# A change to a kernel

A Trainium2 kernel in raw Bass. Each change is traced through the code before it is run; then its result is given, and at the end why.

## The inputs

From the reference program:

~~~python
kernel_name = 'mk_perceiver_d2_seqx_r4_5978d6'
~~~

The reference program's inputs, by name, type and shape:

~~~text
x: float32 [2, 256, 256]
ctx_1024: float32 [2, 4096, 256]
fside_1x1xSxS2_0: float32 [1, 1, 256, 4096]
L0_xattn_Wq: float32 [256, 512]
L0_xattn_Wk: float32 [256, 512]
L0_xattn_Wv: float32 [256, 512]
L0_xattn_Wo: float32 [512, 256]
L0_xattn_bo: float32 [256]
L0_attn_Wq: float32 [256, 256]
L0_attn_Wk: float32 [256, 256]
L0_attn_Wv: float32 [256, 256]
L0_attn_Wb: float32 [256, 4]
L0_attn_Wgamma: float32 [256, 4]
L0_attn_rot_logit: float32 [4]
L0_attn_conv_q: float32 [256, 4]
L0_attn_conv_k: float32 [256, 4]
L0_attn_conv_v: float32 [256, 4]
L0_attn_o_norm_w: float32 [64]
L0_attn_Wo: float32 [256, 256]
L0_attn_frac_conv_w: float32 [4, 256, 2]
L0_attn_frac_gate_w: float32 [256, 1]
L0_attn_frac_gate_b: float32 [1]
L0_attn_mixer_norm_w: float32 [256]
L0_ffn_router_W: float32 [256, 15]
L0_ffn_router_b: float32 [15]
L0_ffn_sW1: float32 [256, 256]
L0_ffn_sb1: float32 [256]
L0_ffn_sW2: float32 [256, 256]
L0_ffn_sb2: float32 [256]
L0_ffn_eW1: float32 [15, 256, 256]
L0_ffn_eb1: float32 [15, 256]
L0_ffn_eW2: float32 [15, 256, 256]
L0_ffn_eb2: float32 [15, 256]
L1_xattn_Wq: float32 [1024, 256]
L1_xattn_Wk: float32 [1024, 256]
L1_xattn_Wv: float32 [1024, 256]
L1_xattn_Wp: float32 [256, 1024]
L1_attn_wq: float32 [256, 256]
L1_attn_bq: float32 [256]
L1_attn_wk: float32 [256, 256]
L1_attn_bk: float32 [256]
L1_attn_wv: float32 [256, 256]
L1_attn_bv: float32 [256]
L1_attn_wo: float32 [256, 256]
L1_attn_bo: float32 [256]
L1_ffn_wf: float32 [256, 256]
L1_ffn_uf: float32 [256, 256]
L1_ffn_bf: float32 [256]
L1_ffn_wi: float32 [256, 256]
L1_ffn_ui: float32 [256, 256]
L1_ffn_bi: float32 [256]
L1_ffn_wc: float32 [256, 256]
L1_ffn_uc: float32 [256, 256]
L1_ffn_bc: float32 [256]
L1_ffn_wo: float32 [256, 256]
L1_ffn_uo: float32 [256, 256]
L1_ffn_bo: float32 [256]
L1_ffn_in_c: float32 [256]
~~~

## The kernel

This version passes the check below. Parts that the changes do not touch are left out, as marked.

~~~python
from contextlib import ExitStack
import numpy as np
import concourse.bass as bass
from concourse import mybir
F32 = mybir.dt.float32
F32R = mybir.dt.float32r
I32 = mybir.dt.int32
ALU = mybir.AluOpType
ACT = mybir.ActivationFunctionType
AX = mybir.AxisListType
P = 128
FREE = 1
B, S, D, S2 = 2, 256, 256, 4096
T = B * S // P
DC = D // P
LN_EPS = 1e-5
class Core:
    def __init__(self, nc, stack):
        self.nc, self.stack = nc, stack
        self.ps = stack.enter_context(nc.psum_tensor("ps", [P, 8, 512], F32))
        self.X = self.sb("X", [P, T, D])
        self.XN = self.sb("XN", [P, T, D])
        self.XNT = self.sb("XNT", [P, DC, T * P])
        self.ident = self.sb("ident", [P, P])
        self.ones = self.sb("ones", [P, P])
# ... lines 26 to 35 left out
        self.CT, self.W, self.BIAS = None, None, None
# ... lines 37 to 39 left out
    def sb(self, name, shape, dtype=F32):
        return self.stack.enter_context(self.nc.sbuf_tensor(name, shape, dtype))
    def sem(self, name):
        return self.stack.enter_context(self.nc.semaphore(name))
def start(nc, c, a):
    cleared = c.sem("ident_cleared")
    with nc.Block() as block:
        @block.sync
        def _(sync):
            load_weights(c, sync, a["wqkv0"], 0)
            load_context(c, sync, a["ctx_t"], 0, range(1))
            sync.dma_start(c.X[:, :, :], a["x"].rearrange("b (u p) d -> p (b u) d", p=P)).then_inc(c.x_in, 16)
            load_context(c, sync, a["ctx_t"], 0, range(1, CONTEXT_CHUNKS))
        @block.vector
        def _(dve):
            dve.memset(c.ones[:, :], 1.0)
# ... lines 56 to 62 left out
def norm_vector_moments(c, dve, k):
    if k == 0:
        dve.wait_ge(c.x_in, 16)
    for t in range(T):
        dve.bn_stats(c.stats[:, t, :], c.X[:, t, :]).then_inc(c.ln_part, 1)
# ... lines 68 to 73 left out
def norm_vector_rows(c, dve, k):
    dve.wait_ge(c.ln_std, k + 1)
    dve.reciprocal(c.inverse[:, :], c.deviation[:, :]).then_inc(c.ln_inv, 1)
    dve.wait_ge(c.ln_inv, k + 1)
    for t in range(T):
        dve.tensor_scalar(c.XN[:, t, :], c.X[:, t, :], c.moments[:, t, 0:1], c.inverse[:, t:t + 1],
                          ALU.subtract, ALU.mult).then_inc(c.ln_rows, 1)
def norm_vector_turned(c, dve, k, bank=0):
    dve.wait_ge(c.ln_turned, k + 1)
    dve.tensor_copy(c.XNT[:, :, :], c.ps[:, bank:bank + DC, :]).then_inc(c.ln_ready, 1)
def norm_tensor(c, pe, k, bank=0):
    for t in range(T):
        pe.wait_ge(c.ln_rows, T * k + t + 1)
        for j in range(DC):
            last = pe.transpose(c.ps[:, bank + j, t * P:(t + 1) * P], c.XN[:, t, j * P:(j + 1) * P], c.ident[:, :])
    last.then_inc(c.ln_turned, 1)
CONTEXT_CHUNKS = 4
def load_weights(c, queue, wqkv, pair):
    queue.dma_start(c.W[:, :, :, :], wqkv[bass.ds(pair, 1), :, :, :, :].rearrange(
# ... lines 93 to 105 left out
def cross_attention(nc, c, k, tag, wqkv, w_out, b_out, ctx_t, biased, heads, scale):
    PAIRS, HD = heads // 2, 64
    START = c.iterations
    END = START + B * PAIRS
    SWITCH = START + PAIRS - 2
    c.iterations, batches_before, loads_before = END, c.batches, c.loads
    c.batches += B
    c.loads += END - START - 1
    stage_loads = 16 * (batches_before // B + 1)
    NG = 8
    KG = S2 // NG
# ... lines 117 to 122 stand in the diff
            return stack.enter_context(nc.sbuf_tensor(f"{tag}_{name}", shape, dtype))
        def sem(name):
            if name not in c.attention:
                c.attention[name] = c.sem(f"cross_{name}")
            return c.attention[name]
        WO = sb("w_out", [P, 2, D])
        QS = sb("queries", [P, S])
        KT = sb("keys", [P, S2])
        VS = sb("values", [P, 2 * NP, P])
        E = sb("scores", [P, NP, HQ, 2, P])
        SUM = sb("sums", [P, HQ, 2, P])
# ... lines 134 to 145 stand in the diff
        piece_done, piece_kept = sem("piece_done"), sem("piece_kept")
        q_done, q_kept = sem("q_done"), sem("q_kept")
        scores_done, scores_kept = sem("scores_done"), sem("scores_kept")
# ... lines 149 to 156 stand in the diff
            return p // PAIRS - START // PAIRS
        def pieces_of(m):
            return V_PIECES if isinstance(m, int) and m == END - 2 else PIECES
        def piece_count(m, piece):
            return NP * m + 24 + pieces_of(m).index(piece) + 1
        def keys_count(p, g):
            if isinstance(p, int) and p == START:
                return NP * START + g + 1
# ... lines 165 to 167 left out
        def loaded(p, sem_of):
            if isinstance(p, int) and p == START:
                return weights_in, stage_loads
            return sem_of, 16 * (p - START + loads_before)
        def scores_bank(kp):
            return c.ps[:, 2 * (kp % 2):2 * (kp % 2) + 2, :].rearrange("p a n -> p (a n)")
        def both(view):
            return view.rearrange("p a b n -> p (a b n)")
        with nc.Block() as block:
            @block.sync
            def _(sync):
                def weights(p, what, sem_of):
                    sync.dma_start(W[:, what, :, :], wqkv[bass.ds((p - START) % PAIRS, 1), :, what, :, :].rearrange(
                        "o p j n -> p (o j) n")).then_inc(sem_of, 16)
                def load(m):
                    if not (isinstance(m, int) and m == START - 1):
                        if not (isinstance(m, int) and m == START):
                            sync.wait_ge(projected, m)
                        sync.dma_start(WO[:, :, :], w_out[bass.ds((m - START) % PAIRS, 1), :, :, :].rearrange(
                            "o p a n -> p (o a) n")).then_inc(w_out_in, 16)
                    if not (isinstance(m, int) and m >= END - 2):
                        sync.wait_ge(q_done, m + 2)
                        weights(m + 2, 0, wq_in)
                        sync.wait_ge(piece_done, keys_count(m + 1, NG - 1))
                        weights(m + 2, 1, wk_in)
                    if not (isinstance(m, int) and (m == START - 1 or m == END - 1)):
                        sync.wait_ge(piece_done, values_count(m, NG - 1))
                        weights(m + 1, 2, wv_in)
                load(START - 1)
                load(START)
                with sync.Fori(START + 1, SWITCH) as m:
# ... lines 199 to 202 left out
                    load_context(c, sync, ctx_t, 1, [j])
                with sync.Fori(SWITCH + 1, END - 2) as m:
                    load(m)
                load(END - 2)
# ... lines 207 to 226 stand in the diff
                    if g == 0:
                        pe.wait_ge(*loaded(p, wk_in))
                    if g % 2 == 0:
                        pe.wait_ge(context_in[g // 2], 16 * (batches_before + row(p)) + 16)
                    for i in range(DC):
                        last = pe.matmul(c.ps[:, bank, :], W[:, 1, i, :], CT[:, i, g * KG:(g + 1) * KG],
                                         start=(i == 0), stop=(i == DC - 1))
                    last.then_inc(piece_done, 1)
                def values(p, g):
                    if g == 0:
                        pe.wait_ge(*loaded(p, wv_in))
                    for n in range(KG // P):
                        for i in range(DC):
                            last = pe.matmul(c.ps[:, PIECE, n * P:(n + 1) * P],
                                             CT[:, i, g * KG + n * P:g * KG + (n + 1) * P], W[:, 2, i, :],
                                             start=(i == 0), stop=(i == DC - 1))
                    last.then_inc(piece_done, 1)
                def piece(m, which):
                    if which not in pieces_of(m):
                        return
                    kind, g = which
                    pe.wait_ge(piece_kept, piece_count(m, which) - 1)
                    if kind == "V":
                        values(m + 1, g)
                    else:
                        keys(m + 2, g, PIECE)
                def queries(p):
                    pe.wait_ge(*loaded(p, wq_in))
                    for i in range(DC):
                        last = pe.matmul(c.ps[:, QUERIES, 0:S], W[:, 0, i, :], c.XNT[:, i, bass.ds(row(p) * S, S)],
                                         start=(i == 0), stop=(i == DC - 1))
                    last.then_inc(q_done, 1)
                def scores(p, kp):
                    first = isinstance(p, int) and p == START
                    if kp % 2 == 0:
                        pe.wait_ge(piece_kept, keys_count(p, kp // 2))
                    if kp == 0:
                        pe.wait_ge(q_kept, p + 1)
                        if not first:
# ... lines 266 to 272 stand in the diff
                        at = (2 * kp + n) * P
                        for h in range(2):
                            half = slice(h * HD, (h + 1) * HD)
                            out = c.ps[:, 2 * (kp % 2) + h, :].rearrange("p (t n j) -> p t n j", t=2, n=2)[:, :, n, :]
                            last = pe.matmul(out, KT[half, at:at + P], QS[half, :].rearrange("p (t j) -> p t j", t=2),
                                             start=True, stop=True)
                    last.then_inc(scores_done, 1)
                def weigh(m, g):
                    pe.wait_ge(piece_kept, values_count(m, g))
                    if g == 0 and not (isinstance(m, int) and m == START):
                        pe.wait_ge(o_kept, m)
                    for kp in (2 * g, 2 * g + 1):
                        pe.wait_ge(exp_done, NP * m + kp + 1)
                        for h in range(2):
                            for n in range(2):
                                last = pe.matmul(c.ps[n * HD:(n + 1) * HD, OUT, h * S:(h + 1) * S],
                                                 VS[:, 2 * kp + n, h * HD:(h + 1) * HD], E[:, kp, 2 * h:2 * h + 2, n, :],
                                                 start=(kp == 0 and h == 0), stop=(kp == NP - 1),
# ... lines 291 to 302 stand in the diff
                        last = pe.transpose(c.ps[:, TURNED_PEAKS, n * P:(n + 1) * P], PEAK[:, n, :], c.ident[:, :])
                    last.then_inc(peaks_turned, 1)
                def spread_peaks(p):
                    pe.wait_ge(peaks_placed, p + 1)
                    pe.matmul(c.ps[:, LOWER, :], c.ones[:, :], DIAG[:, :, :].rearrange("p a n -> p (a n)"),
                              start=True, stop=True).then_inc(peaks_spread, 1)
                def project(m):
                    pe.wait_ge(w_out_in, 16 * m + 16)
# ... lines 311 to 319 stand in the diff
                        if attending:
                            weigh(m, g)
                        if scoring:
                            if g in BEFORE_SCORES:
                                piece(m, BEFORE_SCORES[g])
                            scores(m + 1, 2 * g)
                            scores(m + 1, 2 * g + 1)
                            piece(m, AFTER_SCORES[g])
# ... lines 328 to 334 stand in the diff
                        piece(m, ("K", 5))
                        spread_peaks(m + 1)
                    if attending:
                        project(m)
                    if more_keys:
                        piece(m, ("K", 6))
                        queries(m + 2)
                        piece(m, ("K", 7))
                def first_keys(g):
                    if g >= 4:
                        pe.wait_ge(piece_kept, NP * START + g - 3)
                    keys(START, g, PIECE + g % 4)
                def turn_bias(kp):
# ... lines 348 to 351 left out
                    for n in range(2):
                        for qt in range(2):
                            at = (2 * kp + n) * P
                            last = pe.transpose(c.ps[:, kp % 3, (2 * qt + n) * P:(2 * qt + n + 1) * P],
                                                BIAS[:, qt, at:at + P], c.ident[:, :])
                    last.then_inc(bias_turned, 1)
                first_keys(0)
                first_keys(1)
                norm_tensor(c, pe, k, bank=0)
                if b_out is not None:
                    pe.wait_ge(rest_in, 16)
                    pe.matmul(c.ps[:, 2, 0:D], c.ones[0:1, 0:P], bo[0:1, :], start=True, stop=True).then_inc(b_done, 1)
                pe.wait_ge(c.ln_ready, k + 1)
                queries(START)
                for g in range(2, NG):
                    first_keys(g)
                    if biased:
                        for kp in range(3 * (g - 2), min(3 * (g - 1), NP)):
                            turn_bias(kp)
                if b_out is not None:
                    pe.wait_ge(b_added, T)
# ... lines 373 to 379 stand in the diff
            @block.scalar
            def _(act):
                def keys_out(count, g, bank):
                    act.wait_ge(piece_done, count)
                    act.activation(KT[:, g * KG:(g + 1) * KG], c.ps[:, bank, :], ACT.Copy).then_inc(piece_kept, 1)
                def piece_out(m, which):
# ... lines 386 to 388 left out
                    count = piece_count(m, which)
                    if kind == "K":
                        keys_out(count, g, PIECE)
                    else:
                        act.wait_ge(piece_done, count)
                        act.activation(VS[:, 4 * g:4 * g + 4, :].rearrange("p a n -> p (a n)"), c.ps[:, PIECE, :],
                                       ACT.Copy).then_inc(piece_kept, 1)
                def queries_out(p):
                    act.wait_ge(q_done, p + 1)
                    act.activation(QS[:, :], c.ps[:, QUERIES, 0:S], ACT.Copy, scale=scale).then_inc(q_kept, 1)
                def scores_out(p, kp, attending):
                    act.wait_ge(scores_done, NP * p + kp + 1)
                    if attending:
# ... lines 402 to 410 stand in the diff
                            if g in BEFORE_SCORES:
                                piece_out(m, BEFORE_SCORES[g])
# ... lines 413 to 418 stand in the diff
                            exponential(m, 2 * g + AHEAD + 1)
                    if scoring:
                        piece_out(m, ("V", 6))
# ... lines 422 to 429 stand in the diff
                        exponential(m + 1, 2)
                        exponential(m + 1, 3)
                if b_out is not None:
                    act.dma_start(bo[:, :], b_out.rearrange("(o n) -> o n", o=1)).then_inc(rest_in, 16)
                norm_scalar(c, act, k)
                act.wait_ge(c.ln_std, k + 1)
                keys_out(NP * START + 1, 0, PIECE)
                keys_out(NP * START + 2, 1, PIECE + 1)
                queries_out(START)
# ... lines 439 to 445 stand in the diff
            @block.vector
            def _(dve):
                def scores_out(p, kp, attending):
                    dve.wait_ge(scores_done, NP * p + kp + 1)
                    if attending:
                        dve.wait_ge(summed, NP * (p - 1) + max(kp, 1))
                    dve.tensor_tensor(E[:, kp, :, :, :].rearrange("p (h t) n j -> p h t (n j)", h=2),
                                      scores_bank(kp).rearrange("p (h t n) -> p h t n", h=2, t=2),
                                      BIAS[:, :, kp * 2 * P:(kp + 1) * 2 * P].unsqueeze(1).to_broadcast([P, 2, 2, 2 * P]),
                                      ALU.add).then_inc(scores_kept, 1)
                def peak(p, kp, n):
                    if n == 0:
                        dve.wait_ge(scores_kept, NP * p + kp + 1)
                    highest = c.ps[:, PEAKS, :].rearrange("p (a j) -> p a j", a=HQ)
                    if kp == 0 and n == 0:
                        ins = dve.tensor_copy(highest, E[:, kp, :, n, :])
                    else:
                        dve.wait_ge(peaked, 2 * NP * p + 2 * kp + n)
                        to = PEAK[:, :, :] if kp == NP - 1 and n == 1 else highest
# ... lines 465 to 478 stand in the diff
                                      AX.X, ALU.max, negate=True).then_inc(peaks_found, 1)
                def place_peaks(p):
                    dve.wait_ge(peaks_found, p + 1)
# ... lines 482 to 495 stand in the diff
                            peak(m + 1, kp - 1, 0)
                        if scoring and biased:
                            scores_out(m + 1, kp, attending)
                            if kp > 0:
                                peak(m + 1, kp - 1, 1)
                        if attending and kp + AHEAD < NP:
                            lower(m, kp + AHEAD)
                        if scoring and not biased and kp > 0:
                            peak(m + 1, kp - 1, 1)
# ... lines 505 to 522 stand in the diff
                if b_out is not None:
                    dve.wait_ge(b_done, 1)
                    for t in range(T):
                        dve.tensor_tensor(c.X[:, t, :], c.X[:, t, :], c.ps[:, 2, 0:D], ALU.add).then_inc(b_added, 1)
                if biased:
                    for kp in range(NP):
                        dve.wait_ge(bias_turned, kp + 1)
                        dve.tensor_copy(BIAS[:, :, kp * 2 * P:(kp + 1) * 2 * P],
                                        c.ps[:, kp % 3, :].rearrange("p (t n) -> p t n", t=2)).then_inc(bias_kept, 1)
                    dve.wait_ge(bias_kept, NP)
                dve.wait_ge(piece_kept, NP * START + NG)
# ... lines 534 to 540 stand in the diff
    def __init__(self, eng, sem):
        self.eng, self.sem, self.n = eng, sem, 0
    def add(self, ins):
        ins.then_inc(self.sem, 1)
        self.n += 1
# ... lines 546 to 550 left out
CH = 32
def chunk_masks():
    r = np.arange(P)
    same = (r[:, None] // CH) == (r[None, :] // CH)
    upper, lower = r[None, :] > r[:, None], r[:, None] > r[None, :]
# ... lines 556 to 558 left out
    masks = [-(same & upper).astype(np.float32), (same & ~lower).astype(np.float32),
# ... lines 560 to 565 left out
def angles():
    inv = (1.0 / 10000.0 ** (np.arange(0, 64, 2, dtype=np.float32) / np.float32(64))).astype(np.float32)
    ang = np.arange(S, dtype=np.float32)[:, None] * inv[None, :]
    both = np.stack([np.sin(ang), np.cos(ang)]).reshape(2, 2, P, 32)
    both = np.broadcast_to(both.transpose(2, 0, 1, 3)[:, :, None, :, None, :], (P, 2, B, 2, 4, 32))
    return np.ascontiguousarray(both.reshape(P, 2, T * 4, 32).astype(np.float32))
def delta_rule(nc, c, k, a):
    H, HD, M = 4, 64, T * 4
    NCH = S // CH
    with ExitStack() as stack:
        def sb(name, shape):
            return stack.enter_context(nc.sbuf_tensor(f"delta_{name}", shape, F32))
        def sem(name):
            return c.sem(f"delta_{name}")
        W = sb("w", [P, 3, DC, D])
        W9 = sb("w9", [P, DC, 9])
        WO = sb("wo", [P, DC, D])
        CW = sb("conv_w", [P, 3, DC, 4])
# ... lines 584 to 592 left out
        Y = sb("convolved", [P, 3, DC, T * P])
# ... lines 594 to 611 left out
        X = sb("inv", [P, M, P])
# ... lines 613 to 619 left out
        OT = sb("o_t", [P, DC, T * P])
# ... lines 621 to 638 left out
        ws_done, ut_done, o_done, o_kept, ku_done, state_done = (
            sem("ws_done"), sem("ut_done"), sem("o_done"), sem("o_kept"), sem("ku_done"), sem("state_done"))
# ... lines 641 to 649 left out
        def gram(kind, t, h):
            at = h // 2 * P
            return c.ps[:, 2 + 2 * kind + h % 2, at:at + P]
# ... lines 653 to 655 left out
        def step_at(n, b, h):
            at = (n % 2) * 2 * B * HD + (2 * b + h // 2) * HD
            return slice(at, at + HD)
        def step_of(bank, row, n, b):
            at = (n % 2) * 2 * B * HD + 2 * b * HD
            return c.ps[row, bank:bank + 2, at:at + 2 * HD].rearrange("p a (u d) -> p u a d", d=HD)
        def by_parity(v):
            return v.rearrange("p (u a) d -> p u a d", a=2)
        with nc.Block() as block:
            @block.sync
            def _(sync):
                for i, (to, what) in enumerate([
                    (W[:, :, :, :], a["delta_w"]), (CW[:, :, :, :], a["delta_conv"]), (W9[:, :, :], a["delta_w9"]),
# ... lines 669 to 678 left out
            def _(pe):
# ... lines 680 to 770 left out
                for n in range(NCH):
                    row = slice(n % 4 * CH, n % 4 * CH + CH)
# ... lines 773 to 787 left out
                    if n >= 2:
                        pe.wait_ge(o_kept, B * (n - 1))
# ... lines 790 to 794 left out
                    for b, h in chains:
                        at = (b * H + h) * HD
# ... lines 797 to 820 left out
            def _(act):
# ... lines 822 to 825 left out
                for s in range(1, 3):
                    act.wait_ge(lin_done, s + 1)
                    for j in range(DC):
                        act.activation(Y[:, s, j, :], c.ps[:, 2 + 2 * s + j, :], ACT.Copy,
                                       scale=CW[:, s, j, 3:4]).then_inc(first_tap, 1)
# ... lines 831 to 835 left out
                for s in range(3):
                    act.wait_ge(convolved, DC * (s + 1))
                    act.activation(Y[:, s, :, :], Y[:, s, :, :], ACT.Silu).then_inc(silu_done, 1)
                act.wait_ge(rows_done, 3)
                act.wait_ge(gates_done, 2)
                for m in range(M):
                    act.activation(U[:, m, :], bank2(6)[:, m * HD:(m + 1) * HD], ACT.Copy,
                                   scale=G9[:, m // H, m % H:m % H + 1]).then_inc(v_ready, 1)
# ... lines 844 to 846 left out
                for s in range(3):
                    act.wait_ge(turned, s + 1)
                    act.activation(CT[:, s, :, :], c.ps[:, 2 + 2 * s:4 + 2 * s, :], ACT.Copy).then_inc(turned_kept, 1)
# ... lines 850 to 854 left out
                act.activation(FRS[:, :, 1], FRS[:, :, 0], ACT.Sqrt, scale=1.0 / D, bias=c.eps[:, 0:1]).then_inc(frac_root, 1)
                act.wait_ge(uw_done, 1)
                act.activation(U[:, :, :].rearrange("p m d -> p (m d)"), bank2(2), ACT.Copy).then_inc(uw_kept, 1)
                act.wait_ge(uw_done, 2)
                act.activation(WT[:, :, :], c.ps[:, 4:6, :], ACT.Copy, scale=-1.0).then_inc(uw_kept, 1)
                for n in range(NCH):
                    row = slice(n % 4 * CH, n % 4 * CH + CH)
                    act.wait_ge(o_done, n + 1)
                    for b in range(B):
                        m = (2 * b + n // 4) * H
                        act.activation(by_parity(O[row, m:m + H, :]), step_of(4, row, n, b), ACT.Copy).then_inc(o_kept, 1)
                act.wait_ge(o_sums, 1)
                act.activation(NS[:, 0, :], NQ[:, 0, :], ACT.Sqrt, scale=1.0 / HD, bias=c.eps[:, 0:1]).then_inc(o_roots, 1)
                act.wait_ge(o_turned, 1)
                act.activation(OT[:, :, :], c.ps[:, 0:DC, :], ACT.Copy).then_inc(o_turned_kept, 1)
# ... lines 870 to 896 left out
            def _(dve):
# ... lines 898 to 978 left out
                for t in range(T):
# ... lines 980 to 984 left out
                    dve.tensor_tensor(by_parity(X[:, mats, :]), src[1], by_parity(mask(2)), ALU.mult).then_inc(grams_kept, 1)
                    dve.wait_ge(grams_kept, 3 * t + 2)
                    dve.tensor_tensor(X[:, mats, :], X[:, mats, :], eye, ALU.add).then_inc(x_kept, 1)
# ... lines 988 to 1018 left out
                for n in range(NCH):
                    row = slice(n % 4 * CH, n % 4 * CH + CH)
                    if n >= 1:
                        dve.wait_ge(ws_done, n)
                        for b in range(B):
                            m = (2 * b + n // 4) * H
                            u = by_parity(U[row, m:m + H, :])
                            dve.tensor_tensor(u, u, step_of(2, row, n, b), ALU.add).then_inc(ut_done, 1)
# ... lines 1027 to 1039 left out
                dve.wait_ge(o_kept, B * NCH)
                st.alone(dve.tensor_tensor(R2[:, :, :], O[:, :, :], O[:, :, :], ALU.mult))
                dve.tensor_reduce(NQ[:, 0, :], R2[:, :, :], AX.X, ALU.add).then_inc(o_sums, 1)
# ... lines 1043 to 1055 left out
def experts(nc, c, k, a):
    N, TOP = 15, 3
    E = N + 1
    with ExitStack() as stack:
        def sb(name, shape, dtype=F32):
            return stack.enter_context(nc.sbuf_tensor(f"moe_{name}", shape, dtype))
        def sem(name):
            return c.sem(f"moe_{name}")
# ... lines 1064 to 1069 left out
        TRI = sb("before", [P, N, N])
# ... lines 1071 to 1076 left out
        CW = sb("weights", [P, T, E])
# ... lines 1078 to 1100 left out
        with nc.Block() as block:
# ... lines 1102 to 1115 left out
            def _(act):
# ... lines 1117 to 1120 left out
                def split_weights(i, layer):
                    raw, parts, _ = WEIGHTS[layer]
                    for s in range(2):
# ... lines 1124 to 1126 left out
                        act.activation(parts[:, s, 0, :, :], raw[:, s, :, :], ACT.Copy).then_inc(w_high, 1)
                split_weights(0, 0)
                act.wait_ge(c.ln_ready, k + 1)
                act.activation(XS[:, 0, :, :], c.XNT[:, :, :], ACT.Copy).then_inc(x_high, 1)
# ... lines 1131 to 1136 left out
                for s in range(2):
# ... lines 1138 to 1141 left out
                    for j in range(DC):
                        act.wait_ge(relu, DC * s + j + 1)
                        act.activation(HS[:, s, 0, j, :], HT[:, s, j, :], ACT.Copy).then_inc(h_high, 1)
                with act.Fori(1, E // 2) as i:
                    split_weights(i, 0)
                    split_weights(i, 1)
                    for s in range(2):
# ... lines 1149 to 1151 left out
                        act.activation(HT[:, s, 0, :], c.ps[:, 2 * s, :], ACT.Relu,
                                       bias=B1[:, bass.ds(i * 2 + s, 1), 0]).then_inc(relu, 1)
                        act.wait_ge(relu, 2 * DC + 2 * i - 2 + s + 1)
                        act.activation(HS[:, s, 0, 0, :], HT[:, s, 0, :], ACT.Copy).then_inc(h_high, 1)
                        act.wait_ge(relu_dve, 2 * i - 2 + s + 1)
                        act.activation(HS[:, s, 0, 1, :], HT[:, s, 1, :], ACT.Copy).then_inc(h_high, 1)
# ... lines 1158 to 1212 left out
            def _(pool):
                pool.memset(CW[:, :, N:E], 1.0).then_inc(cw_ready, 1)
# ... lines 1215 to 1228 left out
            def _(dve):
# ... lines 1230 to 1237 left out
                dve.tensor_reduce(MX[:, :], c.ps[:, 7, 0:T * 16].rearrange("p (t n) -> p t n", n=16)[:, :, 0:N],
                                  AX.X, ALU.max, negate=True).then_inc(maxima, 1)
# ... lines 1240 to 1256 left out
                dve.tensor_copy(CWT[:, :], c.ps[0:E, 0, :]).then_inc(cw_t, 1)
                dve.wait_ge(b2_done, 1)
                for t in range(T):
                    dve.tensor_tensor(c.X[:, t, :], c.X[:, t, :], c.ps[:, 2 + t // 2, t % 2 * D:(t % 2 + 1) * D], ALU.add).then_inc(added, 1)
                def add(i):
                    for s in range(2):
                        dve.wait_ge(y_done[s], i + 1)
                        dve.wait_ge(added, i * (2 * T) + T + s * T)
                        for t in range(T):
                            dve.scalar_tensor_tensor(out=c.X[:, t, :],
                                                     in0=c.ps[:, 4 + 2 * s + t // 2, t % 2 * D:(t % 2 + 1) * D],
                                                     scalar=CW[:, t, bass.ds(i * 2 + s, 1)], in1=c.X[:, t, :],
                                                     op0=ALU.mult, op1=ALU.add).then_inc(added, 1)
# ... lines 1270 to 1282 left out
def quantised_attention(nc, c, k, a):
    HW = 16
    NA = 4 * 2 * HW
    names = ["q", "k", "v", "o"]
    with ExitStack() as stack:
        def sb(name, shape, dt=F32):
            return stack.enter_context(nc.sbuf_tensor(f"quant_{name}", shape, dt))
        def sem(name):
            return c.sem(f"quant_{name}")
        W = sb("w", [P, 4, DC, D])
# ... lines 1293 to 1337 left out
        with nc.Block() as block:
            @block.sync
            def _(sync):
                for i, n in enumerate(names):
                    sync.dma_start(W[:, i, :, :], a[f"L1_attn_w{n}"].rearrange("(j p) n -> p j n", p=P)).then_inc(loads, 16)
# ... lines 1343 to 1348 left out
            def _(act):
                norm_scalar(c, act, k)
                for n in range(4):
                    act.wait_ge(w_turned, n + 1)
                    act.activation(WIT[:, n, :, :].rearrange("p i n -> p (i n)"), psb[:, (2 + n) * 1024:(2 + n) * 1024 + 512],
                                   ACT.Copy).then_inc(w_kept, 1)
                act.wait_ge(v_turned, 1)
                act.activation(VT[:, :, :].rearrange("p t n -> p (t n)"), psb[:, 2 * 1024:3 * 1024], ACT.Copy).then_inc(v_kept, 1)
                act.wait_ge(a_turned, 1)
                act.activation(AIT[:, :, :].rearrange("p j n -> p (j n)"), psb[:, 4 * 1024:5 * 1024], ACT.Copy).then_inc(a_kept, 1)
            @block.tensor
            def _(pe):
                calls = [0]
                def gather(n):
# ... lines 1363 to 1367 left out
                    pe.matmul(c.ps[:, 0, 0:n], c.ones[0:n, 0:P], DG[0:n, 0:n], start=True, stop=True).then_inc(spread, 1)
# ... lines 1369 to 1372 left out
                for n in range(4):
                    pe.wait_ge(w_ready, n + 1)
                    for j in range(DC):
                        for i in range(DC):
                            at = (2 + n) * 1024 + i * D + j * P
# ... lines 1378 to 1389 left out
                for t in range(T):
                    for j in range(DC):
                        at = 2 * 1024 + t * D + j * P
                        last = pe.transpose(psb[:, at:at + P], QI[:, 2, j, t * P:(t + 1) * P], IB[:, :])
                last.then_inc(v_turned, 1)
                for ts in range(4):
                    pe.wait_ge(products, ts + 1)
                    for u in range(2):
                        for j in range(DC):
                            at = (ts * 2 + u) * HW + j * 8
# ... lines 1400 to 1407 left out
                for t in range(T):
                    for j in range(DC):
                        at = 4 * 1024 + j * T * P + t * P
# ... lines 1411 to 1425 left out
            def _(dve):
# ... lines 1427 to 1455 left out
                column(0, c.XNT[:, :, :].rearrange("p j n -> p (j n)")).then_inc(col, 1)
# ... lines 1457 to 1501 left out
                for t in range(2):
                    for s in range(2):
                        dve.tensor_tensor(PRD[:, 2 * t + s, :, :], QI[:, 0, :, t * S:(t + 1) * S],
                                          QI[:, 1, :, s * S:(s + 1) * S], ALU.mult).then_inc(products, 1)
# ... lines 1506 to 1596 left out
def recurrent(nc, c, k, a):
    FG, IG, CG, OG = range(4)
    with ExitStack() as stack:
        def sb(name, shape):
            return stack.enter_context(nc.sbuf_tensor(f"cell_{name}", shape, F32))
        def sem(name):
            return c.sem(f"cell_{name}")
        W = sb("w", [P, 4, DC, D])
# ... lines 1605 to 1609 left out
        H = sb("out", [P, DC, T * P])
        loads, state, sums, gates, kept, new = (sem("loads"), sem("state"), sem("sums"), sem("gates"), sem("kept"),
                                                sem("new"))
        o_sums, o_out, o_turned, added = sem("o_sums"), sem("o_out"), sem("o_turned"), sem("added")
        def bank(gate, j):
            return 2 * gate + 2 + j if gate != OG else j
        with nc.Block() as block:
            @block.sync
            def _(sync):
                sync.dma_start(W[:, :, :, :], a["cell_w"]).then_inc(loads, 16)
# ... lines 1620 to 1622 left out
            def _(pe):
# ... lines 1624 to 1631 left out
                def recur(t):
                    pe.wait_ge(state, t + 1)
                    for gate in (FG, IG, CG):
# ... lines 1635 to 1639 left out
                        last.then_inc(sums, 1)
# ... lines 1641 to 1660 left out
            def _(act):
                norm_scalar(c, act, k)
                act.wait_ge(loads, 16 * 3)
                for t in range(B):
                    for n, gate in enumerate((FG, IG, CG)):
                        act.wait_ge(sums, 3 * t + n + 1)
# ... lines 1667 to 1675 left out
            def _(dve):
# ... lines 1677 to 1680 left out
                dve.tensor_copy(C[:, :, :], BV[:, 4, :].unsqueeze(2).to_broadcast([P, DC, S])).then_inc(state, 1)
# ... lines 1682 to 1689 left out
                for t in range(T):
                    dve.wait_ge(o_turned, t + 1)
                    dve.tensor_tensor(c.X[:, t, :], c.X[:, t, :], c.ps[:, 2 + t, 0:D], ALU.add).then_inc(added, 1)
                dve.wait_ge(added, T)
def finish(nc, c, out):
    stored = c.sem("stored")
    with nc.Block() as block:
        @block.sync
        def _(sync):
            sync.dma_start(out.rearrange("b (u p) d -> p (b u) d", p=P), c.X[:, :, :]).then_inc(stored, 16)
            sync.wait_ge(stored, 16)
def build(nc, a, out, stages=range(6)):
    with ExitStack() as stack:
# ... lines 1703 to 1705 left out
        c.W = first.enter_context(nc.sbuf_tensor("weights", [P, 3, DC, P], F32))
# ... lines 1707 to 1770 left out
~~~

## The check

Each version is built for the chip and then run in the instruction-level simulator with its race detector on. The run must end, and the outputs must be finite and agree with the reference within bounds. A version can fail by a data race, a semaphore race, a deadlock, NaN or inf, wrong values, a read of memory that it has not written, or a refusal by the build. The simulator fills memory that was never written with NaN and refuses most reads of bytes that still belong to an earlier tile. The race detector takes semaphore waits and drains, with what follows from them, as order. Queue order serves between TensorE's matmuls and transposes, except in the row-tile case below; on another engine it does not order a compute instruction's write after an earlier compute instruction's read, whatever the distance. It also counts as data races, when nothing orders them, two engines on one PSUM bank and 32-partition quadrant, reads included; two matmuls from different row tiles of one tiling mode into one bank and quadrant; and two Pool instructions in which different Q7 cores both read or both write the same 16 partitions, the cores being counted from each operand's start partition. A wait on an engine's compute instruction covers its earlier compute instructions. Most reads of SBUF or PSUM bytes last written under another tensor's name are refused, padding included.

## Change 1, to the kernel above

~~~diff
--- before.py
+++ after.py
@@ -117,6 +117,8 @@
     NP = 2 * NG
     HQ = 4
     AHEAD = 4
+    BY_POOL = (5, 7, 9, 11, 13)
+    BY_DVE = [kp for kp in range(NP) if kp not in BY_POOL]
     V_PIECES = [piece for piece in PIECES if piece[0] == "V"]
     with ExitStack() as stack:
         def sb(name, shape, dtype=F32):
@@ -134,12 +136,14 @@
         FOLD = sb("sums_folded", [P, HQ, P])
         PEAK = sb("peaks", [P, HQ, P])
         DIAG = sb("peaks_diagonal", [P, HQ, P])
-        SHARE = sb("shares", [P, HQ * P])
+        LOWERS = sb("lower_by", [P, HQ, P])
+        SHARE = sb("shares", [P, HQ])
         OT = sb("heads_out", [P, HQ * P])
+        Y = sb("projected_shares", [P, 2, 2, D])
         bo = sb("b_out", [1, D])
         CT, W, BIAS = c.CT, c.W, c.BIAS
         PIECE, OUT, PEAKS, LOWER = 4, 5, 6, 7
-        SUMS_SPREAD, TURNED_PEAKS, PROJECTED, QUERIES = 0, 1, 2, 3
+        SUMS, TURNED_PEAKS, QUERIES, PROJECTED = 0, 1, 1, 2
         context_in, weights_in = c.context_in, c.weights_in
         wq_in, wk_in, wv_in, w_out_in = sem("wq_in"), sem("wk_in"), sem("wv_in"), sem("w_out_in")
         rest_in = c.sem(f"{tag}_rest_in") if not biased else c.bias_in
@@ -149,8 +153,10 @@
         peaked, peaks_turned, peaks_found = sem("peaked"), sem("peaks_turned"), sem("peaks_found")
         peaks_placed, peaks_spread = sem("peaks_placed"), sem("peaks_spread")
         lowered, exp_done, summed = sem("lowered"), sem("exp_done"), sem("summed")
-        sums_spread, shares_done = sem("sums_spread"), sem("shares_done")
+        sums_turned, shares_done = sem("sums_turned"), sem("shares_done")
+        lower_kept, lowered_too = sem("lower_kept"), sem("lowered_too")
         weighed, o_kept, projected, x_added = sem("weighed"), sem("o_kept"), sem("projected"), sem("x_added")
+        shared = sem("shared")
         b_done, b_added = sem("b_done"), sem("b_added")
         bias_turned, bias_kept = sem("bias_turned"), sem("bias_kept")
         def row(p):
@@ -207,20 +213,52 @@
                 load(END - 1)
             @block.gpsimd
             def _(pool):
-                def sums(m):
-                    for kp in range(1, NP):
-                        pool.wait_ge(exp_done, NP * m + kp + 1)
-                        if kp > 1:
-                            pool.wait_ge(summed, NP * m + kp - 1)
-                        pool.tensor_tensor(both(SUM[:, :, :, :]), both((E[:, 0] if kp == 1 else SUM)[:, :, :, :]),
-                                           both(E[:, kp, :, :, :]), ALU.add).then_inc(summed, 1)
+                def add_up(m, kp):
+                    pool.wait_ge(exp_done, NP * m + kp + 1)
+                    if kp > 1:
+                        pool.wait_ge(summed, NP * m + kp - 1)
+                    pool.tensor_tensor(both(SUM[:, :, :, :]), both((E[:, 0] if kp == 1 else SUM)[:, :, :, :]),
+                                       both(E[:, kp, :, :, :]), ALU.add).then_inc(summed, 1)
+                def fold(m):
                     pool.wait_ge(summed, NP * m + NP - 1)
                     if not (isinstance(m, int) and m == START):
                         pool.wait_ge(shares_done, m)
                     pool.tensor_tensor(FOLD[:, :, :], SUM[:, :, 0, :], SUM[:, :, 1, :], ALU.add).then_inc(summed, 1)
-                sums(START)
-                with pool.Fori(START + 1, END) as m:
-                    sums(m)
+                def lower(m, kp):
+                    pool.wait_ge(lower_kept, m + 1)
+                    pool.wait_ge(scores_kept, NP * m + kp + 1)
+                    at = E[:, kp, :, :, :]
+                    pool.tensor_tensor(at, at, LOWERS[:, :, :].unsqueeze(2).to_broadcast([P, HQ, 2, P]),
+                                       ALU.add).then_inc(lowered_too, 1)
+                def add(m):
+                    tokens = c.X[:, bass.ds(row(m) * 2, 2), :]
+                    for h in range(2):
+                        pool.wait_ge(shared, 4 * m + 2 * h + 2)
+                        if h == 1:
+                            pool.wait_ge(x_added, 2 * m + 1)
+                        pool.tensor_tensor(tokens, Y[:, h, :, :], tokens, ALU.add).then_inc(x_added, 1)
+                def sweep(m, attending, scoring):
+                    for g in range(NG):
+                        if attending and 2 * g + AHEAD + 3 in BY_POOL:
+                            lower(m, 2 * g + AHEAD + 3)
+                        if attending and 2 * g + AHEAD < NP:
+                            add_up(m, 2 * g + AHEAD)
+                            add_up(m, 2 * g + AHEAD + 1)
+                    if attending:
+                        fold(m)
+                        add(m)
+                    if scoring:
+                        add_up(m + 1, 1)
+                        lower(m + 1, AHEAD + 1)
+                        add_up(m + 1, 2)
+                        add_up(m + 1, 3)
+                if b_out is not None:
+                    pool.wait_ge(b_added, T)
+                sweep(START - 1, False, True)
+                sweep(START, True, True)
+                with pool.Fori(START + 1, END - 1) as m:
+                    sweep(m, True, True)
+                sweep(END - 1, True, False)
             @block.tensor
             def _(pe):
                 def keys(p, g, bank):
@@ -266,7 +304,7 @@
                             pe.wait_ge(peaks_found, p)
                     if kp == 0 and not first and not (isinstance(p, int) and p == START + 1):
                         pe.wait_ge(shares_done, p - 1)
-                        pe.wait_ge(x_added, p - 1)
+                        pe.wait_ge(shared, 4 * (p - 1))
                     if kp >= 2:
                         pe.wait_ge(scores_kept, NP * p + kp - 1)
                     for n in range(2):
@@ -291,12 +329,13 @@
                                                  skip_group_check=True)
                     if g == NG - 1:
                         last.then_inc(weighed, 1)
-                def spread_sums(m, scoring):
+                def turn_sums(m, scoring):
                     pe.wait_ge(summed, NP * m + NP)
                     if scoring:
                         pe.wait_ge(scores_kept, NP * (m + 1) + NP - 1)
-                    pe.matmul(c.ps[:, SUMS_SPREAD, :], c.ones[:, :], FOLD[:, :, :].rearrange("p a n -> p (a n)"),
-                              start=True, stop=True).then_inc(sums_spread, 1)
+                    for n in range(HQ):
+                        last = pe.matmul(c.ps[:, SUMS, n:n + 1], FOLD[:, n, :], c.ones[:, 0:1], start=True, stop=True)
+                    last.then_inc(sums_turned, 1)
                 def turn_peaks(p):
                     pe.wait_ge(peaked, 2 * NP * p + 2 * NP)
                     for n in range(HQ):
@@ -311,9 +350,9 @@
                     pe.wait_ge(o_kept, m + 1)
                     for qt in range(2):
                         for h in range(2):
-                            last = pe.matmul(c.ps[:, PROJECTED, qt * D:(qt + 1) * D],
+                            last = pe.matmul(c.ps[:, PROJECTED + h, qt * D:(qt + 1) * D],
                                              OT[:, h * S + qt * P:h * S + (qt + 1) * P], WO[:, h, :],
-                                             start=(h == 0), stop=(h == 1))
+                                             start=True, stop=True)
                     last.then_inc(projected, 1)
                 def sweep(m, attending, scoring, more_keys):
                     for g in range(NG):
@@ -328,7 +367,7 @@
                     if scoring:
                         piece(m, ("V", 6))
                     if attending:
-                        spread_sums(m, scoring)
+                        turn_sums(m, scoring)
                     if scoring:
                         piece(m, ("V", 7))
                         turn_peaks(m + 1)
@@ -373,7 +412,8 @@
                 if biased:
                     pe.wait_ge(bias_kept, NP)
                 sweep(START - 1, False, True, True)
-                with pe.Fori(START, END - 2) as m:
+                sweep(START, True, True, True)
+                with pe.Fori(START + 1, END - 2) as m:
                     sweep(m, True, True, True)
                 sweep(END - 2, True, True, False)
                 sweep(END - 1, True, False, False)
@@ -402,9 +442,24 @@
                         act.wait_ge(summed, NP * (p - 1) + max(kp, 1))
                     act.activation(both(E[:, kp, :, :, :]), scores_bank(kp), ACT.Copy).then_inc(scores_kept, 1)
                 def exponential(p, kp):
-                    act.wait_ge(lowered, NP * p + kp + 1)
+                    if kp in BY_POOL:
+                        act.wait_ge(lowered_too, len(BY_POOL) * p + BY_POOL.index(kp) + 1)
+                    else:
+                        act.wait_ge(lowered, len(BY_DVE) * p + BY_DVE.index(kp) + 1)
                     at = both(E[:, kp, :, :, :])
                     act.activation(at, at, ACT.Exp).then_inc(exp_done, 1)
+                def output(m):
+                    act.wait_ge(weighed, m + 1)
+                    act.activation(OT[:, :], c.ps[:, OUT, :], ACT.Copy).then_inc(o_kept, 1)
+                def take_shares(m):
+                    act.wait_ge(shares_done, m + 1)
+                    act.wait_ge(projected, m + 1)
+                    if not (isinstance(m, int) and m == START):
+                        act.wait_ge(x_added, 2 * m)
+                    for h in range(2):
+                        for qt in range(2):
+                            act.activation(Y[:, h, qt, :], c.ps[:, PROJECTED + h, qt * D:(qt + 1) * D], ACT.Copy,
+                                           scale=SHARE[:, 2 * h + qt:2 * h + qt + 1]).then_inc(shared, 1)
                 def sweep(m, attending, scoring, more_keys):
                     for g in range(NG):
                         if scoring:
@@ -413,6 +468,8 @@
                             if not biased:
                                 scores_out(m + 1, 2 * g, attending)
                                 scores_out(m + 1, 2 * g + 1, attending)
+                            if g == NG - 1 and attending:
+                                output(m)
                             piece_out(m, AFTER_SCORES[g])
                         if attending and 2 * g + AHEAD < NP:
                             exponential(m, 2 * g + AHEAD)
@@ -422,8 +479,13 @@
                         piece_out(m, ("V", 7))
                         piece_out(m, ("K", 5))
                         exponential(m + 1, 0)
+                        exponential(m + 1, 1)
+                    elif attending:
+                        output(m)
+                    if attending:
+                        take_shares(m)
+                    if scoring:
                         piece_out(m, ("K", 6))
-                        exponential(m + 1, 1)
                         if more_keys:
                             queries_out(m + 2)
                         piece_out(m, ("K", 7))
@@ -439,7 +501,8 @@
                 for g in range(2, NG):
                     keys_out(NP * START + g + 1, g, PIECE + g % 4)
                 sweep(START - 1, False, True, True)
-                with act.Fori(START, END - 2) as m:
+                sweep(START, True, True, True)
+                with act.Fori(START + 1, END - 2) as m:
                     sweep(m, True, True, True)
                 sweep(END - 2, True, True, False)
                 sweep(END - 1, True, False, False)
@@ -465,14 +528,18 @@
                         ins = dve.tensor_tensor(to, highest, E[:, kp, :, n, :], ALU.max)
                     ins.then_inc(peaked, 1)
                 def lower(p, kp):
+                    if kp in BY_POOL:
+                        return
                     if kp == 0:
                         dve.wait_ge(peaks_spread, p + 1)
                     at = E[:, kp, :, :, :]
                     dve.tensor_tensor(at, at, c.ps[:, LOWER, :].rearrange("p (a j) -> p a j", a=HQ).unsqueeze(2)
                                       .to_broadcast([P, HQ, 2, P]), ALU.add).then_inc(lowered, 1)
                 def shares(m):
-                    dve.wait_ge(sums_spread, m + 1)
-                    dve.reciprocal(SHARE[:, :], c.ps[:, SUMS_SPREAD, :]).then_inc(shares_done, 1)
+                    dve.wait_ge(sums_turned, m + 1)
+                    if not (isinstance(m, int) and m == START):
+                        dve.wait_ge(shared, 4 * m)
+                    dve.reciprocal(SHARE[:, :], c.ps[:, SUMS, 0:HQ]).then_inc(shares_done, 1)
                 def find_peaks(p):
                     dve.wait_ge(peaks_turned, p + 1)
                     dve.tensor_reduce(c.ps[:, LOWER, 0:HQ], c.ps[:, TURNED_PEAKS, :].rearrange("p (a j) -> p a j", a=HQ),
@@ -482,14 +549,6 @@
                     dve.tensor_tensor(DIAG[:, :, :], c.ident[:, :].unsqueeze(1).to_broadcast([P, HQ, P]),
                                       c.ps[:, LOWER, 0:HQ].unsqueeze(2).to_broadcast([P, HQ, P]),
                                       ALU.mult).then_inc(peaks_placed, 1)
-                def output(m):
-                    dve.wait_ge(weighed, m + 1)
-                    dve.wait_ge(shares_done, m + 1)
-                    dve.tensor_tensor(OT[:, :], c.ps[:, OUT, :], SHARE[:, :], ALU.mult).then_inc(o_kept, 1)
-                def add(m):
-                    dve.wait_ge(projected, m + 1)
-                    tokens = c.X[:, bass.ds(row(m) * 2, 2), :].rearrange("p t n -> p (t n)")
-                    dve.tensor_tensor(tokens, c.ps[:, PROJECTED, :], tokens, ALU.add).then_inc(x_added, 1)
                 def sweep(m, attending, scoring):
                     for kp in range(NP):
                         if scoring and kp > 0:
@@ -505,18 +564,17 @@
                     if scoring:
                         peak(m + 1, NP - 1, 0)
                         peak(m + 1, NP - 1, 1)
-                    if attending:
-                        shares(m)
                     if scoring:
                         find_peaks(m + 1)
                         place_peaks(m + 1)
                     if attending:
-                        output(m)
+                        shares(m)
                     if scoring:
                         for kp in range(AHEAD):
                             lower(m + 1, kp)
-                    if attending:
-                        add(m)
+                            if kp == 1:
+                                dve.tensor_copy(LOWERS[:, :, :].rearrange("p a j -> p (a j)"),
+                                                c.ps[:, LOWER, :]).then_inc(lower_kept, 1)
                 norm_vector_moments(c, dve, k)
                 norm_vector_rows(c, dve, k)
                 norm_vector_turned(c, dve, k, bank=0)
@@ -534,7 +592,8 @@
                 if b_out is not None:
                     dve.wait_ge(b_added, T)
                 sweep(START - 1, False, True)
-                with dve.Fori(START, END - 1) as m:
+                sweep(START, True, True)
+                with dve.Fori(START + 1, END - 1) as m:
                     sweep(m, True, True)
                 sweep(END - 1, True, False)
 class Steps:
~~~

### Trace

1. The diff, in order.
 - Constants: `BY_POOL = (5, 7, 9, 11, 13)` and `BY_DVE` split the lowering of E.
 - Buffers: `SHARE` shrinks from [P, 512] to [P, 4]; `LOWERS` [P, 4, 128] and `Y` [P, 2, 2, 256] are new.
 - Banks: `SUMS, TURNED_PEAKS, QUERIES, PROJECTED = 0, 1, 1, 2`. Queries move from bank 3 to bank 1, and projections now take banks 2 and 3.
 - Semaphores: `sums_turned`, `lower_kept`, `lowered_too`, `shared` are new; `sums_spread` goes.
 - Pool: `add_up`, `fold`, `lower`, `add` in a sweep.
 - TensorE: scores wait on `shared` instead of `x_added`; `turn_sums` writes four columns of bank 0; `project` makes one group per head; START is peeled.
 - ScalarE: `exponential` picks its semaphore, and `output` and `take_shares` move here.
 - VectorE: `lower` skips Pool's blocks, `shares` reads four columns, `LOWERS` is copied, and `output` and `add` leave.

2. Space: SHARE loses 2032 bytes per partition, LOWERS adds 2048 and Y adds 4096, so growth is about 4 KiB. The whole total cannot be formed from the printed lines.

3. Counts of the split. `lowered` rises by 11 per iteration and `lowered_too` by 5. For p=0, kp=5 needs lowered_too 1 and kp=7 needs 2. Pool does kp=5 at the end of the preceding sweep, then `2 * g + AHEAD + 3` gives 7, 9, 11, 13 at g=0..3 and 15 (not in BY_POOL) at g=4. The order matches the index. ScalarE's kp=6 needs 5*... in BY_DVE: index 5, value 11p+6, after VectorE's 0,1,2,3,4,6. This closes.

4. LOWERS: is it written before Pool reads it? `pool.wait_ge(lower_kept, m + 1)` follows the copy made at kp==1 of `lower(m + 1, kp)`. Is the old LOWERS still being read when it is rewritten? VectorE's `shares(m)` waits for `sums_turned`, which follows `fold(m)`, which follows exp_done of all 16 blocks, which includes lowered_too for kp=13. Closed. Pool's writes to E also come after all peak reads, because the copy follows `peaks_spread`, and that follows `peaked` complete.

5. Does the sweep deadlock? Middle trip m: ScalarE at g=7 keeps scores 14 and 15 of m+1, then `output(m)` waits `weighed` m+1. TensorE signals that in `weigh(m, 7)`, ahead of the scores of that g. `turn_sums` needs summed 16m+16, from Pool's `fold`, which needs exponentials up to 15, issued at g=5. `turn_peaks`, `find_peaks`, `place_peaks`, `spread_peaks` follow; VectorE then does `shares(m)` and `lower(m + 1, 0..3)`. ScalarE takes exponentials 0 and 1 and then `take_shares`, waiting on shares_done and projected, both already reachable. Pool's `add(m)` waits shared 4m+2 and 4m+4, which come from `take_shares`, and only afterwards does it need exp_done of m+1. ScalarE's exponentials 2 and 3 need VectorE alone. No cycle shows.

6. Y and X. ScalarE rewrites Y after `x_added, 2 * m`, both Pool adds of m-1. Pool's second add waits `x_added, 2 * m + 1`, its own first add, so the RAW on X is ordered. X's bias add is covered by `pool.wait_ge(b_added, T)`. Pool touches SBUF only: Y and X. Closed. SHARE is rewritten after `shared, 4 * m`; closed too.

7. Steady-state banks. `turn_sums` writes bank 0 after scores_kept 16(m+1)+15, so kp=14 has left banks 0 and 1. `turn_peaks` takes bank 1 after peaked, so all scores are kept, banks 2 and 3 included. `project` into 2 and 3 follows that on the TensorE queue. `queries(m + 2)` writes bank 1 after `spread_peaks`, whose `peaks_placed` wait covers VectorE's read of TURNED_PEAKS. The next `scores(m + 2, 0)` waits q_kept, shares_done and `shared, 4 * (p - 1)`, which for p=m+2 is 4(m+1), exactly the four reads of iteration m. Closed.

8. Prologue banks. Does anything else use bank 1 near `queries(START)`? Earlier: `norm_tensor(c, pe, k, bank=0)` fills banks 0 and 1, and VectorE copies them to XNT; `pe.wait_ge(c.ln_ready, k + 1)` stands before `queries(START)`. That side closes.

9. After it: `queries(START)` writes `c.ps[:, QUERIES, 0:S]`, now bank 1, columns 0..255, all quadrants. Then g=2: `first_keys(2)` has no wait, since its wait holds only for `g >= 4`. If biased, `range(0, 3)` runs turn_bias(0), (1), (2). turn_bias(1) transposes into `c.ps[:, kp % 3, ...]`, bank 1, all four 128-column pieces.
 ScalarE's read of the queries is `act.activation(QS[:, :], c.ps[:, QUERIES, 0:S], ...)` after q_done, raising q_kept. What makes TensorE wait for it before turn_bias(1)? No printed line does: q_kept is waited for only in `scores` at kp==0, much later.

10. Can another wait imply it? ScalarE issues keys_out 0, keys_out 1, then `queries_out(START)`, then keys_out 2. `first_keys(g)` at g=4 needs piece_kept 1 and at g=5 needs 2, both before the queries copy. Only g=6, with piece_kept 3, covers it. By then turn_bias 1, 4, 7 and 10 have all been issued into bank 1 (g=2, 3, 4, 5). `bias_kept` comes from VectorE, whose printed prologue waits on bias_turned, not on ScalarE's queries copy.
 Lines 348 to 351, at the top of turn_bias, are left out. They are unchanged, and under the old map the queries lay in bank 3, which `kp % 3` never reaches, so the old bank use gave no need for a q_kept wait there. A wait for the bias load would not order ScalarE's copy.

11. Consequence when biased. TensorE's write and ScalarE's read of bank 1, columns 0..255, are unordered, and VectorE's `bias_kept` copy of bank 1 is also unordered with ScalarE's read. The Trainium skill's PSUM page says two engines on one bank and quadrant at once raise a collision and that the hardware does not arbitrate. On a late ScalarE, QS would also hold bias values.

12. Is a biased call made? The call in `build` is left out, but `c.BIAS`, `c.bias_in` and the two kinds of `scores_out` are there for it. The unbiased path avoids the fault.

13. Remaining: the `b_out` matmul uses bank 2, apart from bank 1, and `b_added` is waited before the sweep. The four one-column matmuls of `turn_sums` are each start and stop on disjoint columns, so nothing accumulates across them. Both are sound.

14. Weighing: the steady state holds. The one fault is QUERIES in bank 1 while the biased prologue rotates transposes over banks 0, 1 and 2. It is met early and lacks an order on any schedule. The forecast is a data race in PSUM bank 1; the doubt rests on the left-out head of turn_bias and the call arguments.

Verdict before the run: it fails with a data race (chance of passing: 17 in 100).

### Result

The version failed with a data race.

~~~text
PsumBankConflict: PSUM bank conflict (core 0): Activation READ(ps) and the earlier PE WRITE(ps) both use PSUM bank 1, partitions 0-31, and nothing orders them: the earlier instruction is PE instruction #3018 and engine Activation is only synchronized with PE instructions through #3008.
Prior Instruction I-5220 :  PE Matmult out=[dt.float32@ps_set+896:[[4096, 128], [1, 128]]] in=[dt.float32@ident_set:[[128, 128], [1, 128]], dt.float32@bias_set+4480:[[8192, 128], [1, 128]]] start_tensor_calc=True stop_tensor_calc=True is_transpose=True tile_size=(128, 128) tile_position=(0, 0)  update:S[cross_bias_turned]++1
Current Instruction I-6663 : ACT Activation wait:S[cross_q_done]>=9 out=[dt.float32@biased_queries_set:[[256, 128], [1, 256]]] in=[dt.float32@ps_set+512:[[4096, 128], [1, 256]], 0, 0.0625, 0] func=ActivationFunctionType.Copy  update:S[cross_q_kept]++1
~~~

## Trying a fix

Steps 9 to 11 found it: `ps_set+896` with `bias_set+4480` is the last transpose of `turn_bias(1)`, and `ps_set+512`, `cross_q_done` 9, is `queries_out(START)` with START 8. The repair supplies the missing `q_kept` wait, before any bias transpose.

~~~diff
--- before.py
+++ after.py
@@ -403,4 +403,6 @@
                 pe.wait_ge(c.ln_ready, k + 1)
                 queries(START)
+                if biased:
+                    pe.wait_ge(q_kept, START + 1)
                 for g in range(2, NG):
                     first_keys(g)
~~~

TensorE now writes bank 1 only after ScalarE's copy, and VectorE's bias copies inherit that order through `bias_turned`. `q_kept` reaches START + 1 after two key copies and the queries, all issued before the wait, so no cycle arises. No space is added. The unbiased path is unchanged and the steady-state banks recount cleanly; what remains is a later biased fault that this one hid, or something resting on left-out lines. Chance of passing: 88 in 100.

The patched version passed the check.

The run bears out that the `q_kept` wait orders the pair, and the check found no second fault behind it; the patched version was not run on a chip. It cures the fault and keeps the change whole. It gives up an overlap: `first_keys(2)` and `turn_bias(0)`, which write banks 6 and 0, now wait for the queries copy as well. The wait could also stand just before `turn_bias(1)`.

## Why change 1 failed

The deciding rule comes from the PSUM page of the Trainium skill and the check: two engines on one bank and quadrant need an order, whatever their columns. Before the change the queries lay in bank 3, which `kp % 3` never names.

A chip could be harmed: where the two accesses overlap in time, the page gives `PSUM_COLLISION` and wrong reads. The qt=0 transposes also overwrite columns 0 to 255, the queries themselves.

The trace in hindsight. Steps 9 and 10 decided it. One statement in step 9 is false: `first_keys(2)` does have a wait, since `keys` runs `pe.wait_ge(context_in[g // 2], ...)` when `g % 2 == 0`. That wait is on a context load and does not order ScalarE's copy, so the conclusion stands. Step 5 has ScalarE keep the scores, which holds only for the unbiased call; in the biased call VectorE keeps them.

Step 10 rested on left-out lines 348 to 351, inferring no `q_kept` wait there; the message confirms that nothing orders the pair. Step 12 left open whether a biased call is made; `biased_queries_set` and `bias_set` settle it. Step 11's further pair, VectorE's copy of bank 1 against ScalarE's read, is not in the message. The patched version orders it too: VectorE waits for `bias_turned`, which TensorE now raises only after its wait on `q_kept`.

To carry over. When a change moves a PSUM buffer to another bank number, list every other user of that bank, prologue code with computed banks such as `kp % 3` included, and for every two accesses to it by different engines in one quadrant, reads included, find what orders them.
